# A change to a kernel

A Trainium2 kernel in raw Bass. Each change is traced through the code before it is run; then its result is given, and at the end why.

## The inputs

From the reference program:

~~~python
kernel_name = 'mk_prb_d1_jaxref_r2_836a6c'
~~~

The reference program's inputs, by name, type and shape:

~~~text
L0_attn_x: float32 [8, 1024, 512]
L0_attn_time_decay: float32 [16, 1]
L0_attn_time_first: float32 [16, 1]
L0_attn_time_mix: float32 [1, 1, 512]
L0_attn_Wk: float32 [512, 512]
L0_attn_Wv: float32 [512, 512]
L0_attn_Wr: float32 [512, 512]
L0_attn_Wo: float32 [512, 512]
L0_ffn_weight: float32 [512, 512]
L0_ffn_ln_gamma: float32 [512]
L0_ffn_ln_beta: float32 [512]
~~~

## The kernel

This version passes the check below. Parts that the changes do not touch are left out, as marked.

~~~python
from contextlib import ExitStack
import math
import concourse.bass as bass
from concourse import mybir
F32 = mybir.dt.float32
F32R = mybir.dt.float32r
ALU = mybir.AluOpType
ACT = mybir.ActivationFunctionType
AX = mybir.AxisListType
P = 128
TILE = 512
LN_EPS = 1e-5
FFN_LN_EPS = 1e-3
FFN_EPS = 1e-5
QB = 128.0
K_CLAMP = 60.0
K_EPS = 1e-16
POOL_CHUNKS, ACT_CHUNKS = (0, 1), (2, 3)
OTHER_POOL_CHUNKS, OTHER_ACT_CHUNKS = (0,), (1, 2, 3)
ROUND = 1.5 * 2.0 ** 23
SLOT_KINDS = ["ffn_own0", "ffn_other0", "mix_own1", "ffn_own1", "ffn_other1", "mix_next0"]
SLOTS = [(kind, ch) for kind in SLOT_KINDS for ch in range(4)]
SLOT_KINDS_B = ["ffn_other0", "ffn_own0", "mix_own1", "ffn_other1", "ffn_own1", "mix_next0"]
SLOTS_B = [(kind, ch) for kind in SLOT_KINDS_B for ch in range(4)]
STATS_ORDER = ["other0", "own1", "other1", "next0"]
FFN_AFTER = {4: "other0", 9: "own0", 16: "other1", 21: "own1"}
FFN_TILES = ["other0", "own0", "other1", "own1"]
RING = 4
FFN_ROOM = 176640
RWKV_ROOM = 205312
TERNARY_ROOM = 82432
ROW_AFTER = {9: 1, 21: 0}
BANK_USES = {"A": ["attn0", "attn1"],
             "B": ["other0", "attn0", "other1", "attn1"]}
ATTN0_AFTER = 12
def mixed_decay_kernel(nc, x, constants, weights, Wf, out):
    B, T, C = x.shape
    CH = C // P
    Q = TILE // P
    HALF = B // 2
    assert (CH, Q, T // TILE, 2 * HALF) == (4, 4, 2, B)
    CHUNKS = 2 * CH
    GROUPS = 3 * CHUNKS
    x_t = x.rearrange("b (t q p) c -> b t p q c", q=Q, p=P)
    out_t = out.rearrange("b (t q p) c -> b t p q c", q=Q, p=P)
    scratch = nc.dram_tensor("attn_scratch", (HALF, T, C), F32, kind="Internal").ap()
    scratch_t = scratch.rearrange("b (t q p) c -> b t p q c", q=Q, p=P)
    ffn_in = nc.dram_tensor("ffn_input", (B, 2, CH, P, TILE), F32, kind="Internal").ap()
    inv_row = nc.dram_tensor("mix_over_ffn", (HALF, 2, TILE), F32, kind="Internal").ap()
    with ExitStack() as ctx:
        def sb(name, shape, dt=F32, align=32):
            return ctx.enter_context(nc.sbuf_tensor(name, shape, dt, align_bytes=align))
        def sem(name):
            return ctx.enter_context(nc.semaphore(name))
# ... lines 55 to 59 left out
        WH = {n: sb(f"w{n}_hi", [P, CH, C], F32R) for n in names}
        WL = {n: sb(f"w{n}_lo", [P, CH, C], F32R) for n in names}
        WQ = sb("w_ternary", [P, CH, C], F32R)
        X = [sb(f"x{t}", [P, Q, C]) for t in range(2)]
        XN = sb("normed", [P, Q, C])
        ZA = sb("other", [P, Q, C])
        ZB = sb("parked", [P, Q, C])
        U = sb("evacuated", [P, RING, TILE])
        WS = sb("shifted_part", [P, 2, TILE])
        XH = [sb(f"xm_hi{t}", [P, CH, TILE], F32R) for t in range(2)]
        XL = [sb(f"xm_lo{t}", [P, CH, TILE], F32R) for t in range(2)]
        AH = sb("ffn_hi", [P, CH, TILE], F32R)
        AL = sb("ffn_lo", [P, CH, TILE], F32R)
        Y = nc.alloc_sbuf_tensor_at("own_normed", [P, CH, TILE], F32, offset=FFN_ROOM)
        FIRST = nc.alloc_sbuf_tensor_at("first_shifted", [P, CH, TILE + 1], F32, offset=RWKV_ROOM)
        XQ = nc.alloc_sbuf_tensor_at("own_ahead", [P, Q, C], F32, offset=TERNARY_ROOM)
        UNUSED = nc.alloc_sbuf_tensor_at("statistics_terms", [P, 2, TILE], F32, offset=FFN_ROOM + 4 * (CH + 2) * TILE)
        RROW = nc.alloc_sbuf_tensor_at("ffn_over_mix_rows", [P, 2, TILE], F32, offset=FFN_ROOM + 4 * CH * TILE)
        KV = sb("k_and_kv", [P, 2, 2, TILE])
        E = sb("gate", [P, 2, TILE])
        RH = sb("rwkv_hi", [P, CH, TILE], F32R)
        RL = sb("rwkv_lo", [P, CH, TILE], F32R)
        BC = sb("mix_over_ffn_row", [P, TILE])
        S = sb("scans", [P, 2, TILE + 1])
        PLAIN = ZB
# ... lines 85 to 104 left out
        KVR = ctx.enter_context(nc.psum_tensor("kvr", [P, 3, TILE], F32))
        OUT = ctx.enter_context(nc.psum_tensor("out_banks", [P, Q, C], F32))
        TB = ctx.enter_context(nc.psum_tensor("transposed", [P, TILE], F32))
        s_x = [sem(f"x_loaded{t}") for t in range(2)]
        s_xq = [sem(f"first_x_loaded{q}") for q in range(Q)]
        s_xst = [sem(f"x_stored{t}") for t in range(2)]
        s_oth = sem("other_loaded")
        s_fst = [sem(f"ffn_input_stored{r}") for r in range(RING)]
        s_plain = [sem(f"plain_input_stored{ch}") for ch in range(CH)]
# ... lines 114 to 140 left out
        act_row = sem("act_ratio_row_copied")
# ... lines 142 to 157 left out
        dve_out = sem("dve_out_banks_added")
# ... lines 159 to 163 left out
        pool_ratio = sem("pool_ratio_row")
        dve_z = sem("dve_own_ffn_input")
        dve_xn = sem("dve_first_normed")
        s_own = sem("own_ahead_loaded")
# ... lines 168 to 173 left out
        STEPS, MIX_STEPS, OTHER_STEPS, OWN_STEPS = 8, 3, 5, 7
        CREDIT = 1
        BANKS = 4
        def slots_before(b, ph, n):
            return n if ph == "P" else CH + len(SLOTS) * b + n
        def is_virtual(n):
            return SLOTS[n][0].startswith("ffn_own")
        def pe_slots_before(b, ph, n):
            if ph == "P":
                return n
            per_batch = sum(not is_virtual(k) for k in range(len(SLOTS)))
            return CH + per_batch * b + sum(not is_virtual(k) for k in range(n))
        def virtual_before(b, n):
            return 2 * CH * b + sum(is_virtual(k) for k in range(n))
        def ffn_stores_before(b, n):
            return 2 * b + sum(kind.startswith("ffn_own") for kind, _ in SLOTS[n % RING:n:RING])
        def mixes_before(b, n):
            return 2 * CH * (b - HALF) + sum(kind.startswith("mix") for kind, _ in SLOTS_B[:n])
        def splits_before(b, ph, n):
            if ph == "P":
                return n
            if ph == "A":
                return CH + 2 * CH * b + sum(kind.startswith("mix") for kind, _ in SLOTS[:n])
            return CH + 2 * CH * HALF + len(SLOTS) * (b - HALF) + n
        def is_split(ph, n):
            return ph != "A" or SLOTS[n][0].startswith("mix")
        def slot_of(ph, n):
            return ("mix_next0", n) if ph == "P" else (SLOTS_B if ph == "B" else SLOTS)[n]
        def first_slot(kind, ph="A"):
            return (SLOTS_B if ph == "B" else SLOTS).index((kind, 0))
        def normed_count(b, ph, kind):
            if ph == "A":
                return 2 * b + ["mix_own1", "mix_next0"].index(kind) + 1
            return 2 * HALF
        def stats_number(b, ph, tile):
            if ph == "A":
                return 4 * b + STATS_ORDER.index(tile) + 1
            return 4 * HALF + 2 * (b - HALF) + ["own1", "next0"].index(tile) + 1
        def stats_place(ph, tile):
            return ["own1", "next0"].index(tile)
        def dve_stats_before(b, tile):
            return 2 * b + 2 + ["own1", "next0"].index(tile)
        def steps_before(i, ph):
            return STEPS * i if ph == "A" else STEPS * 4 * HALF + MIX_STEPS * (i - 4 * HALF)
        def bank_use(b, ph, what):
            before = Q * BANK_USES[ph].index(what)
            if ph == "A":
                return 2 * Q * b + before
            return 2 * Q * HALF + 4 * Q * (b - HALF) + before
        def slot_ahead(g, is_last):
            return None if is_last and SLOTS[g][0] == "mix_next0" else g
        def ahead_of_part2(n):
            return n is not None and (n + 1 == len(SLOTS) or "mix" in SLOTS[n][0] or "mix" in SLOTS[n + 1][0])
        def shifted(ph, n):
            if ph == "A":
                return (WS[:, 0, :], WS[:, 1, :], BC[:, :], WS[:, 0, :])[n % CH]
            return FIRST[:, n, 1:TILE + 1] if ph == "P" else WS[:, n % 2, :]
        first_banks = [OUT[:, q, :] for q in range(Q)]
        def slot_bank(ph, n):
            if ph == "P":
                return first_banks[n]
            return OUT[:, Q - 1, :] if (n % 2 == 0) == (n > ATTN0_AFTER) else TB[:, :]
        RAW = {"k": ZB[:, :, :], "v": X[1][:, :, :], "r": KV[:, :, :, :].rearrange("p a b n -> p (a b) n"),
# ... lines 237 to 239 left out
        def _(sp):
            def load_weight(n):
                i = names.index(n)
                sp.dma_start(RAW[n], weights[i].rearrange("(i p) c -> p i c", p=P)).then_inc(s_w[i], 16)
# ... lines 244 to 246 left out
            for n in "kvr":
                load_weight(n)
            sp.dma_start(ZA[:, :, :], x_t[HALF, 0]).then_inc(s_oth, 16)
            sp.dma_start(XQ[:, :, :], x_t[0, 1]).then_inc(s_own, 16)
            sp.wait_ge(dve_w, 2 * CH)
            load_weight("o")
            def store_ffn_input(b, n):
                kind, ch = SLOTS[n]
                bb = b + HALF if "other" in kind else b
                sp.wait_ge(act_u, slots_before(b, "A", n) + 1)
                if "other" in kind:
                    sp.dma_start(ffn_in[bb, int(kind[-1]), ch], PLAIN[:, ch, :]).then_inc(s_plain[ch], 16)
                else:
                    sp.dma_start(ffn_in[bb, int(kind[-1]), ch], U[:, n % RING, :]).then_inc(s_fst[n % RING], 16)
            def store_row(b, t):
                sp.wait_ge(pool_inv, 2 * b + t + 1)
                sp.dma_start(inv_row[b, t].rearrange("(q p) -> p q", p=P), inv[:, t, :],
                             allow_slow_non_contiguous=True).then_inc(s_inv[t], 16)
            def load_mix_input(b, t):
                sp.dma_start(XN[:, :, :], ffn_in[b, t].rearrange("c p n -> p c n")).then_inc(s_mix, 16)
                sp.dma_start(BC[:, :], inv_row[b - HALF, t].rearrange("(o n) -> o n", o=1)
                             .to_broadcast([P, TILE])).then_inc(s_bc, 16)
            def load_own(b, t, normed):
                sp.wait_ge(pool_xn, normed)
                sp.wait_ge(act_xn, normed)
                sp.dma_start(XQ[:, :, :], x_t[b, t]).then_inc(s_own, 16)
            def batch_a(b, is_last=False):
                for n in range(7):
                    store_ffn_input(b, n)
                    if n == 5:
                        load_own(b + 1, 0, CREDIT + 2 * b + 1)
                sp.wait_ge(pe_t, pe_slots_before(b, "A", first_slot("ffn_other0") + CH))
                sp.dma_start(ZA[:, :, :], x_t[b + HALF, 1]).then_inc(s_oth, 16)
                store_ffn_input(b, 7)
                store_row(b, 0)
# ... lines 282 to 294 left out
                if not is_last:
                    sp.wait_ge(pe_t, pe_slots_before(b, "A", first_slot("ffn_other1") + CH))
                    sp.dma_start(ZA[:, :, :], x_t[b + HALF + 1, 0]).then_inc(s_oth, 16)
                store_ffn_input(b, 19)
                store_row(b, 1)
                if is_last:
# ... lines 301 to 307 left out
                    for ch in range(CH):
                        sp.dma_start(ZA[:, ch, :], ffn_in[0, 0, ch]).then_inc(s_fld[ch], 16)
                    sp.wait_ge(pe_t, pe_slots_before(b, "A", len(SLOTS)))
                    sp.wait_ge(dve_x, splits_before(b, "A", len(SLOTS)) - 1)
# ... lines 312 to 321 left out
            def load_parked():
                sp.wait_ge(act_q, CH)
                sp.dma_start(ZB[:, :, :], scratch_t[0, 0]).then_inc(s_park, 16)
            def load_ffn_input(b, what, ch):
                bb = b - HALF if "other" in what else b
                i = FFN_TILES.index(what)
                before, last = (b, FFN_TILES[i - 1]) if i else (b - 1, FFN_TILES[-1])
                sp.wait_ge(act_u, slots_before(before, "B", first_slot(f"ffn_{last}", "B") + ch) + 1)
                sp.dma_start(ZA[:, ch, :], ffn_in[bb, int(what[-1]), ch]).then_inc(s_fld[ch], 16)
            def batch_b(b, is_last=False):
                if b > HALF:
                    for ch in range(CH):
                        load_ffn_input(b, "own0", ch)
                sp.wait_ge(dve_out, BANKS + bank_use(b, "B", "other0") + Q)
                sp.dma_start(out_t[b - HALF, 0], ZB[:, :, :]).then_inc(s_parkst, 16)
                for ch in range(CH):
                    load_ffn_input(b, "other1", ch)
                sp.wait_ge(s_parkst, 32 * (b - HALF) + 16)
                sp.dma_start(ZB[:, :, :], scratch_t[b - HALF, 1]).then_inc(s_park, 16)
                if not is_last:
                    sp.wait_ge(pool_v, mixes_before(b, first_slot("mix_own1") + CH))
                    load_mix_input(b + 1, 0)
                sp.wait_ge(dve_out, BANKS + bank_use(b, "B", "attn0") + Q)
                sp.dma_start(out_t[b, 0], X[0][:, :, :]).then_inc(s_xst[0], 16)
                load_ffn_input(b, "own1", 0)
                sp.wait_ge(s_xst[0], 16 * b + 16)
                if not is_last:
                    sp.dma_start(X[0][:, :, :], x_t[b + 1, 0]).then_inc(s_x[0], 16)
                for ch in range(1, CH):
                    load_ffn_input(b, "own1", ch)
                sp.wait_ge(dve_out, BANKS + bank_use(b, "B", "other1") + Q)
                sp.dma_start(out_t[b - HALF, 1], ZB[:, :, :]).then_inc(s_parkst, 16)
                if not is_last:
                    for ch in range(CH):
                        load_ffn_input(b + 1, "other0", ch)
                if not is_last:
                    sp.wait_ge(pool_v, mixes_before(b, len(SLOTS)))
                    load_mix_input(b + 1, 1)
                if is_last:
                    for q in range(Q):
                        sp.wait_ge(dve_out, BANKS + bank_use(b, "B", "attn1") + q + 1)
                        sp.dma_start(out_t[b, 1][:, q, :], X[1][:, q, :]).then_inc(s_xst[1], 16)
                else:
                    sp.wait_ge(dve_out, BANKS + bank_use(b, "B", "attn1") + Q)
                    sp.dma_start(out_t[b, 1], X[1][:, :, :]).then_inc(s_xst[1], 16)
                sp.wait_ge(s_parkst, 32 * (b - HALF) + 32)
                if not is_last:
                    sp.dma_start(ZB[:, :, :], scratch_t[b - HALF + 1, 0]).then_inc(s_park, 16)
                sp.wait_ge(s_xst[1], 16 * b + (16 * Q if is_last else 16))
                if not is_last:
                    sp.dma_start(X[1][:, :, :], x_t[b + 1, 1]).then_inc(s_x[1], 16)
            for b in range(HALF - 1):
                batch_a(b)
            batch_a(HALF - 1, is_last=True)
            for b in range(HALF, B - 1):
                batch_b(b)
            batch_b(B - 1, is_last=True)
        @block.tensor
        def _(pe):
            pe.sem_inc(pe_g, CREDIT)
            pe.sem_inc(pe_row, 2)
            pe.sem_inc(pe_rw, BANKS - 1)
            pe.sem_inc(pe_ah, CH)
            def transpose_slot(b, ph, n, src):
                _, ch = slot_of(ph, n)
                bank = slot_bank(ph, n)
                for q in range(Q):
                    last = nc.tensor.transpose(bank[:, q * P:(q + 1) * P], src[:, q, ch * P:(ch + 1) * P],
                                               ident[:, :])
                last.then_inc(pe_t, 1)
            pe.wait_ge(pool_id, 2)
            for normed in (dve_xn, act_xn):
                pe.wait_ge(normed, CREDIT)
            for m in range(CH):
                transpose_slot(0, "P", m, XN)
            def ratio_row(k, t, bank):
                pe.wait_ge(pool_ratio, k + 1)
                for q in range(Q):
                    last = nc.tensor.transpose(bank[:, q * P:(q + 1) * P],
                                               ratio[:, t, q:q + 1].to_broadcast([P, P]), ident[:, :])
                last.then_inc(pe_row, 1)
            ratio_row(0, 0, TB)
            def slot(b, ph, n):
                kind, ch = slot_of(ph, n)
                pe.wait_ge(act_u, slots_before(b, ph, {4: 0, 5: 0, 16: 12, 17: 12}.get(n, n - 1)))
                if n == 5:
                    pe.wait_ge(dve_out, BANKS + bank_use(b, ph, "attn0"))
                if n == 16:
                    pe.wait_ge(dve_out, BANKS + bank_use(b, ph, "attn1"))
                if n % CH == 0:
                    if "other" in kind:
                        for normed in (pool_za, act_za):
                            pe.wait_ge(normed, 2 * b + int(kind[-1]) + 1)
                    else:
                        for normed in (pool_xn, act_xn):
                            pe.wait_ge(normed, CREDIT + normed_count(b, ph, kind))
                transpose_slot(b, ph, n, ZA if "other" in kind else XN)
            def project(b, ph, g, is_first=False):
                c, m = divmod(g, 3)
                t, j = divmod(c, CH)
                w = names[m]
                pe.wait_ge((act_k, dve_kv, act_r)[m], CREDIT + CHUNKS * b + c)
                for ch in range(CH):
                    if j == 0 and m == 0:
                        slot0 = first_slot("mix_own1") if t == 1 else -CH
                        pe.wait_ge(dve_lo, RING + slots_before(b, ph, slot0 + ch) + 1)
                    if is_first and g < 3:
                        pe.wait_ge(dve_w, m * CH + ch + 1)
                    hi = WH[w][:, ch, j * P:(j + 1) * P]
                    lo = WL[w][:, ch, j * P:(j + 1) * P]
                    nc.tensor.matmul(KVR[:, m, :], hi, XH[t][:, ch, :], start=(ch == 0), stop=False)
                    nc.tensor.matmul(KVR[:, m, :], hi, XL[t][:, ch, :], start=False, stop=False)
                    last = nc.tensor.matmul(KVR[:, m, :], lo, XH[t][:, ch, :], start=False, stop=(ch == CH - 1))
                last.then_inc(pe_g, 1)
            def attn_out(b, ph, t):
                first_bank = bank_use(b, ph, f"attn{t}")
                pe.wait_ge(dve_w, 4 * CH)
                for j in range(CH):
                    pe.wait_ge(dve_rl, RING + CHUNKS * b + 4 * t + j + 1)
                    for q in range(Q):
                        if j == 0 and ph == "A":
                            pe.wait_ge(dve_out, first_bank + q + 1)
                            if q == 0:
                                pe.wait_ge(act_row, 2 * b + 2 + t)
                            if q == Q - 1:
                                pe.wait_ge(act_u, slots_before(b, ph, len(SLOTS) - 1 if t else ATTN0_AFTER))
                        hi, lo = (r[:, j, q * P:(q + 1) * P] for r in (RH, RL))
                        nc.tensor.matmul(OUT[:, q, :], hi, WH["o"][:, j, :], start=(j == 0 and ph == "A"),
                                         stop=False)
                        nc.tensor.matmul(OUT[:, q, :], hi, WL["o"][:, j, :], start=False, stop=False)
                        last = nc.tensor.matmul(OUT[:, q, :], lo, WH["o"][:, j, :], start=False,
                                                stop=(j == CH - 1))
                        if j == CH - 1:
                            last.then_inc(pe_out, 1)
                    if j < CH - 1:
                        last.then_inc(pe_rw, 1)
            def ffn_out(b, what):
                own_tile = what.startswith("own")
                first_bank = bank_use(b, "B", f"attn{what[-1]}" if own_tile else what)
                start_slot = first_slot(f"ffn_{what}", "B")
                pe.wait_ge(act_q, CH)
                for ch in range(CH):
                    pe.wait_ge(dve_lo, RING + slots_before(b, "any", start_slot + ch) + 1)
                    for q in range(Q):
                        if ch == 0:
                            pe.wait_ge(dve_out, first_bank + q + 1)
                        nc.tensor.matmul(OUT[:, q, :], AH[:, ch, q * P:(q + 1) * P], WQ[:, ch, :],
                                         start=(ch == 0), stop=False)
                        last = nc.tensor.matmul(OUT[:, q, :], AL[:, ch, q * P:(q + 1) * P], WQ[:, ch, :],
                                                start=False, stop=(not own_tile and ch == CH - 1))
                        if ch == CH - 1 and not own_tile:
                            last.then_inc(pe_out, 1)
                    if ch < CH - 1 or own_tile:
                        last.then_inc(pe_ah, 1)
            def batch(b, ph, is_last=False, is_first=False):
                for g in range(GROUPS):
                    n = slot_ahead(g, is_last)
                    if ph == "B" or n is not None and is_virtual(n):
                        n = None
                    late = g == ATTN0_AFTER or (is_first and g < 2 * CH)
                    if late and n is not None:
                        project(b, ph, g, is_first)
                        slot(b, ph, n)
                    else:
                        if n is not None:
                            slot(b, ph, n)
                        project(b, ph, g, is_first)
                    if ph == "B" and g in FFN_AFTER:
                        ffn_out(b, FFN_AFTER[g])
                    if ph == "A" and g in ROW_AFTER:
                        t = ROW_AFTER[g]
                        pe.wait_ge(dve_out, bank_use(b, ph, f"attn{1 - t}") + 1)
                        ratio_row(2 * b + 2 - t, t, OUT[:, 0, :])
                    if g == ATTN0_AFTER:
                        attn_out(b, ph, 0)
                attn_out(b, ph, 1)
            batch(0, "A", is_first=True)
            with pe.Fori(1, HALF) as b:
                batch(b, "A")
            with pe.Fori(HALF, B - 1) as b:
                batch(b, "B")
            batch(B - 1, "B", is_last=True)
        @block.scalar
        def _(act):
            nc.scalar.preload_act_table_set("natural_log_exp_and_others")
            act.sem_inc(act_k, CREDIT)
            act.sem_inc(act_r, CREDIT)
            act.sem_inc(act_osum, CREDIT)
            def copy_row(k, t, bank):
                act.wait_ge(pe_row, 2 + k + 1)
                nc.scalar.activation(RROW[:, t, :], bank, ACT.Copy).then_inc(act_row, 1)
            def evacuate(b, ph, n):
                kind, ch = slot_of(ph, n)
                bank = slot_bank(ph, n)
                m = slots_before(b, ph, n)
                mix = kind.startswith("mix")
                virtual = ph == "A" and is_virtual(n)
                if virtual:
                    act.wait_ge(dve_z, virtual_before(b, n) + 1)
                elif ph != "B":
                    act.wait_ge(pe_t, pe_slots_before(b, ph, n) + 1)
                act.wait_ge(dve_lo, m + 1)
                if mix and ph != "P":
                    act.wait_ge(dve_x, splits_before(b, ph, n) - (1 if ph == "B" else 2 if n % CH else 0))
                r = n % RING
                if ph == "A":
                    act.wait_ge(s_fst[r], 16 * ffn_stores_before(b, n))
                if mix and ph == "B":
                    act.wait_ge(pool_v, mixes_before(b, n) + 1)
                    nc.scalar.activation(WS[:, n % 2, :], U[:, r, :], ACT.Copy,
                                         scale=tmx1[:, ch:ch + 1]).then_inc(act_u, 1)
                elif mix:
                    if ph != "P":
                        nc.scalar.activation(Y[:, ch, :], bank, ACT.Copy)
                    nc.scalar.activation(shifted(ph, n), bank, ACT.Copy,
                                         scale=tmx1[:, ch:ch + 1]).then_inc(act_u, 1)
                elif ph == "A":
                    if "other" in kind:
                        act.wait_ge(dve_w, CH)
                        act.wait_ge(s_plain[ch], 16 * (2 * b + int(kind[-1])))
                        nc.scalar.activation(PLAIN[:, ch, :], bank, ACT.Copy)
                    nc.scalar.activation(U[:, r, :], Y[:, ch, :] if virtual else bank, ACT.Identity,
                                         bias=bet[:, ch:ch + 1],
                                         scale=gam[:, ch:ch + 1]).then_inc(act_u, 1)
                else:
                    act.wait_ge(s_fld[ch], 16 * (CH * (b - HALF) + FFN_TILES.index(kind[4:]) + 1))
                    if "other" in kind:
                        nc.scalar.activation(U[:, r, :], ZA[:, ch, :], ACT.Copy,
                                             scale=sc[:, 2:3]).then_inc(act_u, 1)
                    else:
                        nc.scalar.activation(U[:, r, :], ZA[:, ch, :], ACT.Identity, bias=betb[:, ch:ch + 1],
                                             scale=gamb[:, ch:ch + 1]).then_inc(act_u, 1)
            def high_part(b, ph, n):
                kind, ch = slot_of(ph, n)
                if not is_split(ph, n):
                    return
                act.wait_ge(dve_x, splits_before(b, ph, n) + 1)
                if kind.startswith("mix"):
                    t = int(kind[-1])
# ... lines 561 to 575 left out
            def other_sums(b, t):
                act.wait_ge(s_oth, 32 * b + 16 * t + 16)
                for q in range(Q):
                    for i, func in enumerate((ACT.Identity, ACT.Square)):
                        act.wait_ge(act_osum, CREDIT + 2 * Q * (2 * b + t - 1) + 2 * q + i - 1)
                        nc.scalar.activation(UNUSED[:, i, :], ZA[:, q, :], func, bias=ZA[:, q, 0:1], scale=-1.0,
                                             accum_out=osum[:, i, q:q + 1]).then_inc(act_osum, 1)
            def normalise(b, ph, kind):
                t = int(kind[-1])
                if "other" in kind:
                    tile, dst, src, stats = f"other{t}", ZA, ZA, oth
                else:
                    tile, dst, src, stats = ("own1" if t else "next0"), XN, XQ, own[:, t]
# ... lines 589 to 596 left out
            NORMALISE_AT = {2: "ffn_other0", 6: "mix_own1", 14: "ffn_other1", 18: "mix_next0"}
            def weight_hi(n, chunks=range(CH)):
                act.wait_ge(s_w[names.index(n)], 16)
                for ch in chunks:
                    nc.scalar.activation(WH[n][:, ch, :], RAW[n][:, ch, :], ACT.Copy).then_inc(hi_w[n], 1)
# ... lines 602 to 624 left out
            def exp_k(b, c):
                act.wait_ge(pe_g, CREDIT + GROUPS * b + 3 * c + 1)
                act.wait_ge(dve_rl, CHUNKS * b + c + 1)
                nc.scalar.activation(KV[:, c % 2, 0, :], KVR[:, 0, :], ACT.Exp).then_inc(act_k, 1)
            def exp_r(b, c):
                act.wait_ge(pe_g, CREDIT + GROUPS * b + 3 * c + 3)
                nc.scalar.activation(E[:, c % 2, :], KVR[:, 2, :], ACT.Exp, scale=-1.0).then_inc(act_r, 1)
                act.wait_ge(act_r, CREDIT + CHUNKS * b + c + 1)
                nc.scalar.activation(E[:, c % 2, :], E[:, c % 2, :], ACT.Ln, bias=one_c[:, :]).then_inc(act_le, 1)
            def ln_sums(b, c):
                act.wait_ge(dve_sum, CREDIT + CHUNKS * b + c + 1)
                nc.scalar.activation(KV[:, c % 2, 0, :], KV[:, c % 2, 0, :], ACT.Ln,
                                     bias=eps_k[:, :]).then_inc(act_ls, 1)
            def quotient(b, c):
                act.wait_ge(dve_l, CHUNKS * b + c + 1)
                nc.scalar.activation(E[:, c % 2, :], E[:, c % 2, :], ACT.Exp, scale=-1.0).then_inc(act_y, 1)
            def rwkv_hi(b, ph, c):
                t, j = divmod(c, CH)
                act.wait_ge(dve_rw, CHUNKS * b + c + 1)
                if j < CH - 1:
                    act.wait_ge(pe_rw, 3 * (2 * b + t) + j + 1)
                elif t == 1:
                    act.wait_ge(pe_out, bank_use(b, ph, "attn0") + Q)
                else:
                    act.wait_ge(pe_rw, 3 * (2 * b) + CH - 1)
                    if ph == "B":
                        act.wait_ge(pe_out, bank_use(b, ph, "other0"))
                nc.scalar.activation(RH[:, j, :], KV[:, c % 2, 1, :], ACT.Copy).then_inc(act_rh, 1)
            def batch(b, ph, is_last=False, last_a=False):
                last = None
                for g in range(GROUPS):
# ... lines 656 to 718 left out
        def _(dve):
            V = nc.vector
# ... lines 721 to 731 left out
            V.memset(FIRST[:, :, 0:1], 0.0)
            def stats_of(j, i, src, place, ph, first=False):
                if not first:
                    dve.wait_ge(pool_step, STEPS + steps_before(i - 1, ph))
                    dve.wait_ge(dve_mv, j)
                for q in range(Q):
                    if first:
                        dve.wait_ge(s_xq[q], 16)
                    last = V.bn_stats(bnst[:, q, :], src[:, q, :])
                last.then_inc(dve_bn, 1)
                dve.wait_ge(dve_bn, j + 1)
                dve.sem_inc(dve_past, 1)
                for q in range(Q):
                    last = V.bn_aggr(mv[:, place, q, :], bnst[:, q, :])
                last.then_inc(dve_mv, 1)
            stats_of(0, 0, X[0], 0, "A", first=True)
            dve.wait_ge(s_small, 16)
            V.tensor_scalar(tmx1[:, :], tmx[:, :], -1.0, 1.0, ALU.mult, ALU.add).then_inc(dve_c, 1)
            def tile_stats(b, ph, tile, is_last):
                dve.wait_ge(s_own, 16 * (2 * b + (2 if tile == "next0" else 1)))
                stats_of(dve_stats_before(b, tile), stats_number(b, ph, tile), XQ, stats_place(ph, tile), ph)
            def mix_or_clip(b, ph, n):
                kind, ch = slot_of(ph, n)
                m = slots_before(b, ph, n)
                r = n % RING
                dve.wait_ge(act_u, m + 1)
                if ph == "P":
                    bank, scale = first_banks[n], tmx[:, ch:ch + 1]
                    V.scalar_tensor_tensor(U[:, r, :], bank, scale, FIRST[:, n, 0:TILE],
                                           ALU.mult, ALU.add).then_inc(dve_x, 1)
                elif kind.startswith("mix") and ph == "B":
                    scale = tmx[:, ch:ch + 1]
                    if kind.endswith("0"):
                        V.tensor_copy(last_x[:, ch:ch + 1], WS[:, n % 2, TILE - 1:TILE])
                        V.tensor_scalar(U[:, r, 0:1], U[:, r, 0:1], scale, None, ALU.mult)
                    else:
                        V.scalar_tensor_tensor(U[:, r, 0:1], U[:, r, 0:1], scale, last_x[:, ch:ch + 1],
                                               ALU.mult, ALU.add)
                    V.scalar_tensor_tensor(U[:, r, 1:TILE], U[:, r, 1:TILE], scale, WS[:, n % 2, 0:TILE - 1],
                                           ALU.mult, ALU.add).then_inc(dve_x, 1)
                elif kind.startswith("mix"):
                    scale = tmx[:, ch:ch + 1]
                    if kind.endswith("0"):
                        V.tensor_copy(last_x[:, ch:ch + 1], shifted(ph, n)[:, TILE - 1:TILE])
                        V.tensor_scalar(U[:, r, 0:1], Y[:, ch, 0:1], scale, None, ALU.mult)
                    else:
                        V.scalar_tensor_tensor(U[:, r, 0:1], Y[:, ch, 0:1], scale, last_x[:, ch:ch + 1],
                                               ALU.mult, ALU.add)
                    V.scalar_tensor_tensor(U[:, r, 1:TILE], Y[:, ch, 1:TILE], scale, shifted(ph, n)[:, 0:TILE - 1],
                                           ALU.mult, ALU.add).then_inc(dve_x, 1)
                elif ph == "A":
                    if n == 0:
                        dve.wait_ge(dve_mx, b + 1)
                    col = n if n < first_slot("mix_own1") else n - CH
                    V.tensor_reduce(am[:, col:col + 1], U[:, r, :], AX.X, ALU.max,
                                    apply_absolute_value=True).then_inc(dve_lo, 1)
                else:
                    V.tensor_scalar(U[:, r, :], U[:, r, :], sc[:, 4:5], sc[:, 3:4], ALU.min,
                                    ALU.max).then_inc(dve_x, 1)
            def low_part(b, ph, n):
                kind, ch = slot_of(ph, n)
                if not is_split(ph, n):
                    return
                dve.wait_ge(act_h, splits_before(b, ph, n) + 1)
                if kind.startswith("mix"):
                    t = int(kind[-1])
                    hi, lo = XH[t][:, ch, :], XL[t][:, ch, :]
                else:
                    hi, lo = AH[:, ch, :], AL[:, ch, :]
                V.tensor_tensor(lo, U[:, n % RING, :], hi.bitcast(F32), ALU.subtract).then_inc(dve_lo, 1)
            def weight_lo(n, chunks=range(CH)):
                for ch in chunks:
                    dve.wait_ge(hi_w[n], ch + 1)
                    V.tensor_tensor(WL[n][:, ch, :], RAW[n][:, ch, :], WH[n][:, ch, :].bitcast(F32),
                                    ALU.subtract).then_inc(dve_w, 1)
            dve.wait_ge(pool_step, STEPS + MIX_STEPS)
            dve.sem_inc(dve_past, 1)
            for q in range(3):
                last = V.tensor_scalar(XN[:, q, :], X[0][:, q, :], own[:, 0, 0, q:q + 1], own[:, 0, 1, q:q + 1],
                                       ALU.mult, ALU.add)
            last.then_inc(dve_xn, 1)
            weight_lo("k", [0, 1, 2])
            mix_or_clip(0, "P", 0)
            mix_or_clip(0, "P", 1)
            low_part(0, "P", 0)
            mix_or_clip(0, "P", 2)
            low_part(0, "P", 1)
            weight_lo("k", [3])
            mix_or_clip(0, "P", 3)
            low_part(0, "P", 2)
            low_part(0, "P", 3)
            weight_lo("v")
            def first_ffn_input(ch):
                dve.wait_ge(act_row, 1)
                V.tensor_tensor(Y[:, ch, :], first_banks[ch], RROW[:, 0, :], ALU.mult).then_inc(dve_z, 1)
            first_ffn_input(0)
            weight_lo("r")
            V.tensor_copy(last_x[:, :], FIRST[:, :, TILE])
            first_ffn_input(1)
            def ternary_sum():
                dve.wait_ge(s_w[4], 16)
                V.tensor_reduce(sc[:, 0:1], ZB[:, :, :], AX.XY, ALU.add,
                                apply_absolute_value=True).then_inc(dve_q, 1)
            def quantise():
                dve.wait_ge(pool_sum, 1)
                V.tensor_scalar(sc[:, 2:3], sc[:, 1:2], 1.0 / (C * C), None, ALU.mult).then_inc(dve_s, 1)
                dve.wait_ge(dve_s, 2)
                V.tensor_scalar(sc[:, 3:4], sc[:, 2:3], FFN_EPS, None, ALU.add).then_inc(dve_s, 1)
                dve.wait_ge(dve_s, 3)
                V.reciprocal(sc[:, 4:5], sc[:, 3:4]).then_inc(dve_q, 1)
                dve.wait_ge(dve_q, 2)
                V.tensor_scalar(ZB[:, :, :], ZB[:, :, :], sc[:, 4:5], ROUND, ALU.mult, ALU.add).then_inc(dve_q, 1)
            dve.wait_ge(act_c, 2)
            def clamp_k(b, c):
                dve.wait_ge(act_k, CREDIT + CHUNKS * b + c + 1)
                V.tensor_scalar(KV[:, c % 2, 0, :], KV[:, c % 2, 0, :], math.exp(K_CLAMP), None,
                                ALU.min).then_inc(dve_min, 1)
            def recurrence(b, c):
                t, j = divmod(c, CH)
                kv = KV[:, c % 2]
                dve.wait_ge(pe_g, CREDIT + GROUPS * b + 3 * c + 2)
                dve.wait_ge(dve_min, CHUNKS * b + c + 1)
                V.tensor_tensor(kv[:, 1, :], kv[:, 0, :], KVR[:, 1, :], ALU.mult).then_inc(dve_kv, 1)
                dve.wait_ge(dve_sum, CREDIT + CHUNKS * b + c)
                if t == 0:
                    V.memset(S[:, :, 0:1], 0.0)
                else:
                    V.tensor_copy(S[:, :, 0:1], state[:, j, :].rearrange("p (a o) -> p a o", o=1))
                dec = decay[:, j:j + 1].to_broadcast([P, TILE])
                for i in range(2):
                    if i == 1:
                        dve.wait_ge(dve_kv, CREDIT + CHUNKS * b + c + 1)
                    last = V.tensor_tensor_scan(S[:, i, 1:TILE + 1], dec, kv[:, i, :],
                                                0.0 if t == 0 else state[:, j, i:i + 1], ALU.mult, ALU.add)
                last.then_inc(dve_scan, 1)
                dve.wait_ge(dve_scan, CHUNKS * b + c + 1)
                if t == 0:
                    V.tensor_copy(state[:, j, :].rearrange("p (a o) -> p a o", o=1), S[:, :, TILE:TILE + 1])
                V.scalar_tensor_tensor(kv, kv, first[:, j:j + 1], S[:, :, 0:TILE], ALU.mult,
                                       ALU.add).then_inc(dve_sum, 1)
            def denominator(b, c):
                dve.wait_ge(act_ls, CHUNKS * b + c + 1)
                V.tensor_tensor(E[:, c % 2, :], E[:, c % 2, :], KV[:, c % 2, 0, :], ALU.add).then_inc(dve_l, 1)
            def rwkv(b, c):
                dve.wait_ge(act_y, CHUNKS * b + c + 1)
                V.tensor_tensor(KV[:, c % 2, 1, :], KV[:, c % 2, 1, :], E[:, c % 2, :], ALU.mult).then_inc(dve_rw, 1)
            def rwkv_lo(b, c):
                dve.wait_ge(act_rh, CHUNKS * b + c + 1)
                V.tensor_tensor(RL[:, c % CH, :], KV[:, c % 2, 1, :], RH[:, c % CH, :].bitcast(F32),
                                ALU.subtract).then_inc(dve_rl, 1)
            def add_out(b, ph, what, banks=None):
                use = bank_use(b, ph, what)
                t = int(what[-1])
                if what.startswith("attn"):
                    tile = X[t]
                    dve.wait_ge(s_x[t], 16 * (b + t))
                else:
                    tile = ZB
                    dve.wait_ge(s_park, 32 * (b - HALF) + 16 * t + 16)
                for q in range(Q) if banks is None else banks:
                    dve.wait_ge(pe_out, use + q + 1)
                    V.tensor_tensor(tile[:, q, :], tile[:, q, :], OUT[:, q, :], ALU.add).then_inc(dve_out, 1)
            def own_ffn_input(b, n):
                kind, ch = SLOTS[n]
                t = int(kind[-1])
                dve.wait_ge(act_row, 2 * b + t + 1)
                if t:
                    dve.wait_ge(act_u, slots_before(b, "A", first_slot("mix_own1") + ch) + 1)
                else:
                    dve.wait_ge(act_u, slots_before(b, "A", first_slot("mix_next0") + ch - len(SLOTS)) + 1)
                V.tensor_tensor(Y[:, ch, :], Y[:, ch, :], RROW[:, t, :], ALU.mult).then_inc(dve_z, 1)
            STATS_AT = {2: "own1", 14: "next0"}
            OWN_FFN_AT = {10: [12], 11: [13], 12: [14, 15]}
            ADDS_AT = {5: [("other0", [0])], 6: [("other0", [1])], 7: [("other0", [2, 3])],
                       17: [("other1", [0])], 18: [("other1", [1])], 19: [("other1", [2, 3])]}
            def batch(b, ph, is_last=False, last_a=False, is_first=False):
                last = None
                for g in range(GROUPS):
                    c, m = divmod(g, 3)
                    n = slot_ahead(g, is_last)
                    if is_first and g == 2:
                        first_ffn_input(2)
                        first_ffn_input(3)
                        dve.wait_ge(s_oth, 16)
                        stats_of(1, 1, ZA, 1, "A")
                    if is_first and 7 <= g < 7 + CH:
                        weight_lo("o", [g - 7])
                    if ph == "A" and g == GROUPS - 2:
                        recurrence(b, c)
                        rwkv(b, c - 1)
                        break
                    if m == 2 and c and c != CH and g != ATTN0_AFTER - 1:
                        rwkv_lo(b, c - 1)
                    part1_first = ahead_of_part2(n)
                    if part1_first:
                        mix_or_clip(b, ph, n)
                    early = ph == "B" and g == GROUPS - 1 and not is_last
                    if early:
                        denominator(b, CHUNKS - 1)
                    if ph == "A" and g == ATTN0_AFTER - 2:
                        low_part(b, ph, last - 1)
                    if last is not None and not (ph == "A" and g == ATTN0_AFTER - 3):
                        low_part(b, ph, last)
                    for what, banks in (ADDS_AT.get(g, ()) if ph == "B" else ()):
                        add_out(b, ph, what, banks)
                    if g == ATTN0_AFTER:
                        recurrence(b, CH - 1)
                    if n is not None and not part1_first:
                        mix_or_clip(b, ph, n)
                    last = n
                    if g == ATTN0_AFTER - 1:
                        low_part(b, ph, last)
                        last = None
                        rwkv_lo(b, c - 1)
                    if ph == "A" and g in STATS_AT:
                        tile_stats(b, ph, STATS_AT[g], is_last)
                    if last_a and g == 21:
                        gamma()
                    if m == 0:
                        clamp_k(b, c)
                        if c:
                            denominator(b, c - 1)
                            if c == CH:
                                rwkv(b, c - 1)
                                rwkv_lo(b, c - 1)
                                add_out(b, ph, "attn0")
                    elif m == 1:
                        if c and c != CH:
                            rwkv(b, c - 1)
                        if c != CH - 1:
                            recurrence(b, c)
                    if ph == "A":
                        for n in OWN_FFN_AT.get(g, ()):
                            own_ffn_input(b, n)
                if ph == "A":
                    denominator(b, CHUNKS - 1)
                    rwkv_lo(b, CHUNKS - 2)
                    mix_or_clip(b, ph, last + 1)
                    rwkv(b, CHUNKS - 1)
                    low_part(b, ph, last)
                    mix_or_clip(b, ph, last + 2)
                    rwkv_lo(b, CHUNKS - 1)
                    for n in (last + 1, last + 2):
                        low_part(b, ph, n)
                else:
                    if not early:
                        denominator(b, CHUNKS - 1)
                    if last is not None:
                        low_part(b, ph, last)
                    rwkv(b, CHUNKS - 1)
                    rwkv_lo(b, CHUNKS - 1)
                if last_a:
                    ternary_sum()
                    quantise()
                    scales()
                if ph == "A" and not last_a:
                    for ch in range(CH):
                        own_ffn_input(b + 1, ch)
                add_out(b, ph, "attn1")
                if ph == "A" and not last_a:
                    largest(b)
            def largest(b):
                dve.wait_ge(dve_lo, RING + slots_before(b, "A", first_slot("mix_next0")))
                V.tensor_tensor(mx[:, :], mx[:, :], am[:, :], ALU.max).then_inc(dve_mx, 1)
            def gamma():
                largest(HALF - 1)
                dve.wait_ge(dve_mx, HALF + 1)
                V.tensor_reduce(sc[:, 5:6], mx[:, :], AX.X, ALU.max).then_inc(dve_s, 1)
            def scales():
                dve.wait_ge(pool_max, 1)
                V.scalar_tensor_tensor(sc[:, 7:8], sc[:, 6:7], 1.0 / QB, sc[:, 2:3], ALU.mult,
                                       ALU.mult).then_inc(dve_s, 1)
                dve.wait_ge(dve_s, 4)
                V.tensor_scalar(sc[:, 4:5], sc[:, 7:8], QB - FFN_EPS, None, ALU.mult)
                V.tensor_scalar(sc[:, 3:4], sc[:, 7:8], -QB + FFN_EPS, None, ALU.mult).then_inc(dve_s, 1)
                V.tensor_scalar(gamb[:, :], gam[:, :], sc[:, 2:3], None, ALU.mult)
                V.tensor_scalar(betb[:, :], bet[:, :], sc[:, 2:3], None, ALU.mult).then_inc(dve_s, 1)
                dve.wait_ge(dve_s, 5)
            batch(0, "A", is_first=True)
            with dve.Fori(1, HALF - 1) as b:
                batch(b, "A")
# ... lines 1013 to 1017 left out
        def _(pool):
            G = nc.gpsimd
# ... lines 1020 to 1026 left out
            def step(i, ph, k, instruction):
                instruction.then_inc(pool_step, 1)
                pool.wait_ge(pool_step, STEPS + steps_before(i, ph) + k)
                pool.sem_inc(pool_past, 1)
            def mix_scale(j, i, ph, r, dst):
                mean, var = mv[:, r, :, 0], mv[:, r, :, 1]
                pool.wait_ge(dve_mv, j + 1)
                pool.sem_inc(pool_past, 1)
                G.tensor_scalar(st[:, 5, :], mean, -1.0, 0.0, ALU.mult, ALU.add)
                step(i, ph, 1, G.tensor_scalar(st[:, 0, :], var, 1.0, LN_EPS, ALU.mult, ALU.add))
                step(i, ph, 2, G.tensor_tensor(dst[:, 0, :], st[:, 0, :], half_neg[:, :], ALU.pow))
                step(i, ph, 3, G.tensor_tensor(dst[:, 1, :], st[:, 5, :], dst[:, 0, :], ALU.mult))
            def ffn_scale(i, r, dst, b, t):
                var = mv[:, r, :, 1]
                step(i, "A", 4, G.tensor_tensor(st[:, 1, :], var, dst[:, 0, :], ALU.mult))
                step(i, "A", 5, G.tensor_tensor(st[:, 2, :], st[:, 1, :], dst[:, 0, :], ALU.mult))
                step(i, "A", 6, G.tensor_scalar(st[:, 3, :], st[:, 2, :], 1.0, FFN_LN_EPS, ALU.mult, ALU.add))
                pool.wait_ge(pe_row, 2 * b + t + 1)
                pool.sem_inc(pool_past, 1)
                step(i, "A", OWN_STEPS, G.tensor_tensor(ratio[:, t, :], st[:, 3, :], half_neg[:, :], ALU.pow))
                pool.sem_inc(pool_ratio, 1)
                pool.sem_inc(pool_step, STEPS - OWN_STEPS)
            def normalise(dst, src, stats, ffn, done, chunks=POOL_CHUNKS):
                pool.sem_inc(pool_past, 1)
                for q in chunks:
                    last = G.tensor_scalar(dst[:, q, :], src[:, q, :], stats[:, 2 * ffn, q:q + 1],
                                           stats[:, 2 * ffn + 1, q:q + 1], ALU.mult, ALU.add)
                last.then_inc(done, 1)
# ... lines 1055 to 1058 left out
            def call(b, tile):
                return stats_number(b, "A", tile), stats_place("A", tile)
            def mix_call(b, ph, tile):
                return dve_stats_before(b, tile), stats_number(b, ph, tile), ph, stats_place(ph, tile)
            def other(b, tile, first=False):
                i, t = stats_number(b, "A", tile), int(tile[-1])
                if first:
# ... lines 1066 to 1068 left out
                    step(i, "A", 1, G.tensor_scalar(st[:, 4, :], mv[:, 1, :, 1], float(C * C), 0.0, ALU.mult,
                                                    ALU.add))
                    pool.sem_inc(pool_step, 1)
                else:
# ... lines 1073 to 1076 left out
                    step(i, "A", 1, G.tensor_tensor(st[:, 2, :], osum[:, 0, :], osum[:, 0, :], ALU.mult))
                    G.tensor_tensor(st[:, 5, :], st[:, 3, :], ZA[:, :, 0], ALU.subtract)
                    step(i, "A", 2, G.tensor_tensor(st[:, 4, :], st[:, 1, :], st[:, 2, :], ALU.subtract))
                step(i, "A", 3, G.tensor_scalar(st[:, 0, :], st[:, 4, :], (1.0 + FFN_LN_EPS) / (C * C),
                                                LN_EPS * FFN_LN_EPS, ALU.mult, ALU.add))
                step(i, "A", 4, G.tensor_tensor(oth[:, 2, :], st[:, 0, :], half_neg[:, :], ALU.pow))
                step(i, "A", OTHER_STEPS, G.tensor_tensor(oth[:, 3, :], st[:, 5, :], oth[:, 2, :], ALU.mult))
                normalise(ZA, ZA, oth, 1, pool_za, OTHER_POOL_CHUNKS)
                step(i, "A", 6, G.tensor_scalar(st[:, 1, :], st[:, 4, :], 1.0 / (C * C), LN_EPS, ALU.mult, ALU.add))
                step(i, "A", 7, G.tensor_tensor(st[:, 2, :], st[:, 1, :], half_neg[:, :], ALU.pow))
                step(i, "A", 8, G.tensor_tensor(st[:, 3, :], st[:, 0, :], half_pos[:, :], ALU.pow))
                pool.wait_ge(s_inv[t], 16 * b + 16)
                G.tensor_tensor(inv[:, t, :], st[:, 3, :], st[:, 2, :], ALU.mult).then_inc(pool_inv, 1)
            def batch_a(b, is_last=False):
                mix_scale(*mix_call(b, "A", "own1"), own[:, 1])
                pool.wait_ge(pe_t, pe_slots_before(b, "A", 0))
                normalise(XN, XQ, own[:, 1], 0, pool_xn)
                ffn_scale(*call(b, "own1"), own[:, 1], b, 1)
                other(b, "other1")
                mix_scale(*mix_call(b, "A", "next0"), own[:, 0])
                pool.wait_ge(pe_t, pe_slots_before(b, "A", first_slot("ffn_own1")))
                normalise(XN, XQ, own[:, 0], 0, pool_xn)
                ffn_scale(*call(b, "next0"), own[:, 0], b + 1, 0)
                if not is_last:
                    other(b + 1, "other0")
            def mix_input(b, n):
                kind, ch = SLOTS_B[n]
                tile = 2 * (b - HALF) + (kind == "mix_next0") + 1
                if ch == 0:
                    pool.wait_ge(s_mix, 16 * tile)
                    pool.wait_ge(s_bc, 16 * tile)
                pool.wait_ge(dve_lo, slots_before(b, "B", n) + 1)
                G.tensor_tensor(U[:, n % RING, :], XN[:, ch, :], BC[:, :], ALU.mult).then_inc(pool_v, 1)
            def batch_b(b, is_last=False):
                for n in range(len(SLOTS_B)):
                    if SLOTS_B[n][0] == "mix_own1" or (SLOTS_B[n][0] == "mix_next0" and not is_last):
                        mix_input(b, n)
# ... lines 1114 to 1127 left out
_X, _WEIGHTS, _FFN = "L0_attn_x", ["L0_attn_Wk", "L0_attn_Wv", "L0_attn_Wr", "L0_attn_Wo"], "L0_ffn_weight"
def kernel(**inputs):
# ... lines 1130 to 1134 left out
    C = x.shape[2]
    def by_channel(a):
        return np.repeat(a.reshape(-1), C // a.size).reshape(C // P, P).T
# ... lines 1138 to 1140 left out
    weights = np.ascontiguousarray(np.stack([ins[n].T for n in _WEIGHTS]))
    nc = bacc.Bacc("TRN2", target_bir_lowering=False, num_devices=1)
    arrays = {"in_x": x, "in_constants": constants, "in_weights": weights,
              "in_ffn_weight": np.ascontiguousarray(ins[_FFN])}
    args = [nc.dram_tensor(n, a.shape, mybir.dt.from_np(a.dtype), kind="ExternalInput").ap()
            for n, a in arrays.items()]
    result = nc.dram_tensor("out", x.shape, F32, kind="ExternalOutput").ap()
# ... lines 1148 to 1151 left out
~~~

## The check

Each version is built for the chip and then run in the instruction-level simulator with its race detector on. The run must end, and the outputs must be finite and agree with the reference within bounds. A version can fail by a data race, a semaphore race, a deadlock, NaN or inf, wrong values, a read of memory that it has not written, or a refusal by the build. The simulator fills memory that was never written with NaN and refuses most reads of bytes that still belong to an earlier tile. The race detector takes semaphore waits and drains, with what follows from them, as order. Queue order serves between TensorE's matmuls and transposes, except in the row-tile case below; on another engine it does not order a compute instruction's write after an earlier compute instruction's read, whatever the distance. It also counts as data races, when nothing orders them, two engines on one PSUM bank and 32-partition quadrant, reads included; two matmuls from different row tiles of one tiling mode into one bank and quadrant; and two Pool instructions in which different Q7 cores both read or both write the same 16 partitions, the cores being counted from each operand's start partition. A wait on an engine's compute instruction covers its earlier compute instructions. Most reads of SBUF or PSUM bytes last written under another tensor's name are refused, padding included.

## Change 1, to the kernel above

~~~diff
--- before.py
+++ after.py
@@ -827,6 +827,8 @@
             first_ffn_input(0)
             weight_lo("r")
             V.tensor_copy(last_x[:, :], FIRST[:, :, TILE])
+            dve.wait_ge(s_oth, 16)
+            stats_of(1, 1, ZA, 1, "A")
             first_ffn_input(1)
             def ternary_sum():
                 dve.wait_ge(s_w[4], 16)
@@ -909,11 +911,17 @@
                 for g in range(GROUPS):
                     c, m = divmod(g, 3)
                     n = slot_ahead(g, is_last)
-                    if is_first and g == 2:
-                        first_ffn_input(2)
-                        first_ffn_input(3)
-                        dve.wait_ge(s_oth, 16)
-                        stats_of(1, 1, ZA, 1, "A")
+                    if is_first and g < 2:
+                        if g == 0:
+                            clamp_k(b, c)
+                            first_ffn_input(2)
+                        else:
+                            recurrence(b, c)
+                            mix_or_clip(b, ph, 0)
+                            mix_or_clip(b, ph, 1)
+                            first_ffn_input(3)
+                        last = n
+                        continue
                     if is_first and 7 <= g < 7 + CH:
                         weight_lo("o", [g - 7])
                     if ph == "A" and g == GROUPS - 2:
~~~

### Trace

1. Hunks, in order.
   - Hunk 1, vector queue, before `batch`: `dve.wait_ge(s_oth, 16)` and `stats_of(1, 1, ZA, 1, "A")` move ahead of `first_ffn_input(1)`. They touch ZA, `bnst`, `mv[:, 1]`, `dve_bn`, `dve_past` and `dve_mv`.
   - Hunk 2, `batch` with `is_first`: g = 0 becomes `clamp_k(0,0)`, `first_ffn_input(2)`. g = 1 becomes `recurrence(0,0)`, `mix_or_clip` 0 and 1, `first_ffn_input(3)`. Both end in `last = n; continue`, and the old block at g = 2 goes. Touched: KV, KVR, S, `state`, `decay`, `first`, U, `am`, Y, RROW, OUT banks 2 and 3, `dve_z`, `dve_lo`, `dve_min`, `dve_kv`, `dve_scan`, `dve_sum`.

2. Old vector order: input 0, weight_lo r, copy of `last_x`, input 1, then reduce 0, clamp, reduce 1, recurrence, input 2, input 3, stats(1), reduce 2. New order: input 0, weight_lo r, copy, stats(1), input 1, clamp, input 2, recurrence, reduce 0, reduce 1, input 3, reduce 2. The set of instructions is the same: four inputs, so `dve_z` still reaches 4, and two reduces in the same relative order, so `dve_lo` goes 8, 9, 10 as before.

3. Does the `continue` skip anything? In the old g = 0, n = 0 and `ahead_of_part2(0)` is false since slots 0 and 1 are `ffn_own0`. `last` is None, so the work was reduce 0 and clamp. In the old g = 1, `low_part(0,"A",0)` returns through `is_split`; then came reduce 1 and recurrence. STATS_AT and OWN_FFN_AT have no key 0 or 1. Nothing is dropped.

4. Can the earlier stats(1) hang? Its waits are `s_oth >= 16`, `pool_step >= STEPS + steps_before(0) = 8`, `dve_mv >= 1` and `dve_bn >= 2`, the last on its own `bn_stats`. The vector queue has already waited for `pool_step` 11, and stats(0) gave `dve_mv` 1. The ZA load is issued by the sync queue before its `sp.wait_ge(dve_w, 2 * CH)`; the printed loads carry no wait, though lines 244 to 246 are left out. At this place `dve_w` is 12 at least. No cycle is visible.

5. Are the stats buffers safe? `bnst` was read by stats(0)'s `bn_aggr`, and `dve_mv >= 1` waits for that. `mv[:, 1]` was not written by stats(0), which used place 0. `dve_past` is incremented in the same order as before: stats(0), the first normalisation, stats(1).

6. Can the reordered clamp hang? `clamp_k(0,0)` waits `act_k >= 2`, from `exp_k(0,0)`, which needs `pe_g >= 2`. The scalar `batch` is partly left out, but in the passing code the old clamp stood behind only reduce 0. Reduce 0 gives `dve_lo` 9, first required by the evacuation of slot 4 (m = 8). That evacuation needs PE slot 4, which follows `project(0,"A",3)`, waiting `act_k >= 2`. So `exp_k(0,0)` cannot stand behind it. `dve_z` was 2 at the old clamp and is 2 at the new one.

7. Recurrence: `pe_g >= 3` comes from projects 0 and 1, which need credits in `act_k` and `dve_kv`, `dve_w` 8 and `dve_lo` up to 8. All hold. Reduces 0 and 1 need `act_u` 5 and 6, that is, inputs 0 and 1, both earlier. Input 3 behind reduce 1 was already so. No deadlock is found.

8. Is KV safe? Raw r lives in KV; `weight_lo("r")` still precedes input 1 on the vector queue, as before. RROW's row 0 is read by inputs 1 to 3 under the same `act_row >= 1`.

9. What depended on the place of stats(1)? A wait on an engine's compute instruction covers its earlier compute instructions, so a waiter for `dve_mv >= 2` used to be ordered after inputs 2 and 3. Those inputs read PSUM: `V.tensor_tensor(Y[:, ch, :], first_banks[ch], RROW[:, 0, :], ALU.mult)`, with `first_banks[3] = OUT[:, 3, :]`. The question is who writes OUT bank 3 next.

10. `slot_bank("A", n)`: `(n % 2 == 0) == (n > 12)`. n = 4 gives True == False, so TB. n = 5 gives False == False, so `OUT[:, Q - 1, :]`, bank 3. Slot 5 is thus the first transpose into the bank that input 3 reads.

11. What orders PE slot 5 after input 3? Its own waits: the map `5: 0` gives `act_u >= slots_before(0,"A",0) = 4`, only the preliminary evacuations. Then `dve_out >= BANKS + 0 = 4`; neither `first_ffn_input` nor anything printed before `add_out` increments `dve_out`, and the first `add_out` is at g = 12, long after slot 5. So the 4 must be an opening credit, which says nothing of input 3.

12. Earlier waits on the PE queue: slot 4 waits `pool_za >= 1` and `act_za >= 1`. The normalisation of other0 needs the aggregate in `mv[:, 1]`, hence `dve_mv` 2. In the old code that gave the chain input 3, stats(1), pool, `pool_za`, slot 4, slot 5. In the new code stats(1) precedes inputs 1, 2 and 3, so the chain carries none of them.

13. Do the projections replace it? For g < 8 in the first batch the project comes first. project 3: `act_k >= 2`, `exp_k(0,0)`, ahead of the clamp. project 4: `dve_kv >= 2`, the first multiply of `recurrence(0,0)`; input 3 now comes after recurrence and after two reduces, so it is not covered, while input 2 is. project 5: `act_r >= 2`, the first activation of `exp_r(0,0)`, whose printed wait is `pe_g >= 4`.

14. One path remains: a scalar evacuation of slot 3 (`dve_z >= 4`) placed before `exp_r(0,0)` or before the scalar share of the other0 normalisation (NORMALISE_AT key 2). The scalar `batch` lines that place these are left out and are not guessed at; printed keys put the normalisation at g = 2, and nothing printed puts evacuation 3 ahead of it.

15. Consequence: on the printed lines, the PE may transpose slot 5 into OUT bank 3 while the vector engine still reads it for input 3. The Trainium skill's PSUM page says the hardware does not arbitrate between a TensorE write and a VectorE read of one bank and quadrant; it raises an error and the reader gets wrong data. The detector needs a semaphore chain, not a likely timing, and the diff adds none.

16. Banks 0 to 2: their next writers come later. `ratio_row` at g = 9 and `attn_out` at g = 12 follow projections that wait for `dve_kv` of chunk 1 and later, issued after input 3. Only bank 3 is exposed. Y is safe, since evacuation 3 waits `dve_z >= 4` before the same queue rewrites it.

17. Weighing: counts, shapes and values agree, and no deadlock appears. The fault is the lost order between `first_ffn_input(3)` reading OUT bank 3 and PE slot 5 writing it, formerly held by `dve_mv`. Only an unseen scalar order could restore it. The forecast is a data race on that PSUM bank.

Verdict before the run: it fails with a data race (chance of passing: 29 in 100).

### Result

The version failed with a data race.

~~~text
PsumBankConflict: PSUM bank conflict (core 0): PE WRITE(out_banks) and the earlier DVE READ(out_banks) both use PSUM bank 6, partitions 0-31, and nothing orders them: the earlier instruction is DVE instruction #61 and engine PE is only synchronized with DVE instructions through #53.
Prior Instruction I-4784 : DVE TensorTensor wait:S[act_ratio_row_copied]>=1 out=[dt.float32@own_normed_49_set+1536:[[2048, 128], [1, 512]]] in=[dt.float32@out_banks_set+1536:[[2048, 128], [1, 512]], dt.float32@ffn_over_mix_rows_53_set:[[1024, 128], [1, 512]]] op=AluOpType.mult  update:S[dve_own_ffn_input]++1
Current Instruction I-642 :  PE Matmult wait:S[dve_out_banks_added]>=4 out=[dt.float32@out_banks_set+1536:[[2048, 128], [1, 128]]] in=[dt.float32@ident_set:[[128, 128], [1, 128]], dt.float32@other_set+128:[[2048, 128], [1, 128]]] start_tensor_calc=True stop_tensor_calc=True is_transpose=True tile_size=(128, 128) tile_position=(0, 0) 
~~~

## Trying a fix

Step 15 found this fault: PE Matmult I-642 is slot 5, writing `OUT` bank 3 (PSUM bank 6). DVE instruction #61, I-4784, is `first_ffn_input(3)`. PE is synchronized only through #53. Slot 5 needs `dve_z >= CH`, the fourth input's increment.

~~~diff
--- before.py
+++ after.py
@@ -482,4 +482,6 @@
                     if late and n is not None:
                         project(b, ph, g, is_first)
+                        if is_first and n == CH + 1:
+                            pe.wait_ge(dve_z, CH)
                         slot(b, ph, n)
                     else:
~~~

The fourth `dve_z` increment belongs to `first_ffn_input(3)`, so slot 5 follows its read. Input 3 needs projects 0 and 1 and evacuations 0 and 1, none behind slot 5 on printed lines; the old chain made even slot 4 wait for input 3. Later increments come from the same queue, so no semaphore race is expected. Bank TB keeps its order through input 0's `act_row` wait. The remaining risk is a second lost order among left-out lines. Chance of passing: 88 in 100.

The patched version passed the check.

The pass confirms that waiting for the fourth `dve_z` increment restores the lost order and brings no deadlock the check finds; the patched version was not run on a chip. The patch cures the fault and keeps the whole change. It gives up the overlap of slot 5 with input 3, which was the race, and with the vector instructions between the `dve_kv` multiply and input 3. Issuing `first_ffn_input(3)` ahead of `recurrence` would be another place, since `project` 4 waits for that multiply; that form was not run.

## Why change 1 failed

The check's rule decides: accesses of two engines to one PSUM bank and quadrant must be ordered by waits or drains, directly or through other engines. Before the change, the statistics stood behind input 3, and a wait on an engine's compute instruction covers its earlier compute instructions, so `pool_za` at slot 4 carried that read. The Trainium skill's PSUM page says colliding readers mostly get wrong data, so a run on a chip can give wrong data too; none was made.

The trace in hindsight. The forecast of the trace was right. Steps 9 to 13 decided it, and they hold: the order lost with `dve_mv`, slot 5 as the next writer of bank 3, and the `dve_kv` multiply as the furthest vector instruction reached. Step 14 left open whether an unseen scalar order restored the wait; the failing run settles that it did not. Step 12's link from `dve_mv` to `pool_za`, and step 8's safety of KV, rest partly on left-out lines. The patched version shows no deadlock or race in the checker for the moved clamp, recurrence and statistics, and no second fault appeared.

To carry over. When an instruction is moved on one queue, list every wait elsewhere on it or on later instructions, and check which earlier reads and writes that wait covered. If a covered access now comes later than the instruction waited for, the next access elsewhere that conflicts with it needs another order after it, direct or through other waits; in PSUM any access to the same bank and quadrant by another engine conflicts.
